# A change to a kernel

A Trainium2 kernel in raw Bass. Each change is traced through the code before it is run; then its result is given, and at the end why.

## The inputs

From the reference program:

~~~python
kernel_name = 'mk_gnn_resnorm_d4_gnn_r8_6d6cba'
~~~

The reference program's inputs, by name, type and shape:

~~~text
x: float32 [6250, 128]
src: int32 [106250]
dst: int32 [106250]
edge_attr_16: float32 [106250, 16]
edge_attr_4: float32 [106250, 4]
edge_attr_64: float32 [106250, 64]
node_vec1: float32 [6250, 1]
L0_gnn_Wl0: float32 [128, 256]
L0_gnn_bl0: float32 [256]
L0_gnn_Wr0: float32 [128, 256]
L0_gnn_g0: float32 [256]
L0_gnn_b0: float32 [256]
L0_gnn_Wl1: float32 [256, 256]
L0_gnn_bl1: float32 [256]
L0_gnn_Wr1: float32 [256, 256]
L0_gnn_g1: float32 [256]
L0_gnn_b1: float32 [256]
L0_gnn_Wp: float32 [256, 128]
L0_gnn_bp: float32 [128]
L2_gnn_W_sc0: float32 [32, 32]
L2_gnn_W_sc1: float32 [32, 32]
L2_gnn_W_l1_0: float32 [32, 32]
L2_gnn_W_l1_1: float32 [32, 32]
L2_gnn_W_fc1: float32 [64, 64]
L2_gnn_W_fc2: float32 [64, 128]
L2_gnn_W_l2_A0: float32 [32, 32]
L2_gnn_W_l2_B0: float32 [32, 32]
L2_gnn_W_l2_C1: float32 [32, 32]
L2_gnn_W_l2_D1: float32 [32, 32]
L2_gnn_W_l3_A: float32 [32, 1]
L2_gnn_W_l3_B: float32 [32, 1]
L3_gnn_W_ep: float32 [16, 16]
L3_gnn_b_ep: float32 [16]
L3_gnn_W_lin: float32 [128, 128]
L3_gnn_W_edge: float32 [16, 128]
L3_gnn_att_src: float32 [4, 32]
L3_gnn_att_dst: float32 [4, 32]
L3_gnn_att_edge: float32 [4, 32]
L3_gnn_bias: float32 [128]
L3_gnn_ln_g: float32 [128]
L3_gnn_ln_b: float32 [128]
~~~

## The kernel

This version passes the check below. Parts that the changes do not touch are left out, as marked.

~~~python
from contextlib import ExitStack
import numpy as np
import concourse.bass as bass
from concourse import mybir
F32 = mybir.dt.float32
I32 = mybir.dt.int32
I16 = mybir.dt.int16
BF16 = mybir.dt.bfloat16
ALU = mybir.AluOpType
ACT = mybir.ActivationFunctionType
AX_X = mybir.AxisListType.X
P = 128
# ... lines 13 to 15 left out
TILES = -(-N // P)
NP = TILES * P
ETILES = -(-E // P)
U = 8
LAG = 3
BUFS = 4
SIDE = 2 * P + 16
# ... lines 23 to 25 left out
BODIES = -(-ETILES // U)
# ... lines 27 to 31 left out
HID = 256
CH = 448
# ... lines 34 to 37 left out
G = 7
GROUPS = TILES // G
XW = 132
HW = 136
HR = HW + D
# ... lines 43 to 45 left out
NT = TILES + 1
# ... lines 47 to 51 left out
CHUNKS = tuple((g, n, min(n + 4, UPTO[g])) for g in range(NG) for n in range(PART[g].start, PART[g].stop, 4))
# ... lines 53 to 67 left out
    def __init__(self, eng, sem, base=0, took=None):
        self.eng, self.sem, self.base, self.n, self.took = eng, sem, base, 0, took
    def put(self, ins):
        ins.then_inc(self.sem, 1)
        self.n += 1
        return ins
# ... lines 74 to 80 left out
def build(nc, a, out):
    ctx = ExitStack()
    def dram(name, shape, dt=F32):
        return nc.dram_tensor(name, shape, dt).ap()
    with ctx:
        def sb(name, shape, dt=F32, where=ctx):
            return where.enter_context(nc.sbuf_tensor(name, shape, dt))
# ... lines 88 to 94 stand in the diff
            "x1": dram("x1_tab", (NP, XW)),
            "fx": dram("fx_tab", (NP, FW)),
            "h": dram("h_tab", (NP, HR)),
            "own": dram("own_tab", (NP, HR)),
        }
        s = {
            "srcS": sb("srcS", [P, STEPS], I32),
# ... lines 102 to 106 left out
            "tileT": sb("tileT", [1, WINDOWS], I32),
            "groupT": sb("groupT", [1, NT], I32),
            "trips": sb("trips", [1, 1], I32),
            "src8": sb("src8x", [P, U], I32),
            "dst8": sb("dst8x", [P, U]),
            "work8": sb("work8x", [P, 4, U]),
            "iota": sb("iota", [P, P]),
# ... lines 114 to 117 left out
            "ones_h": sb("ones_h", [P, P], BF16),
            "tri": sb("tri", [P, P], BF16),
# ... lines 120 to 126 stand in the diff
            "eptr": sb("eptr", [P, TILES]),
            "base": sb("base", [P, 1]),
            "span_deg": sb("span_deg", [P, TILES]),
            "span_at": sb("span_at", [P, 2, TILES], I32),
            "span_src": sb("span_src", [P, TILES, SPAN + 2 * NG + 2], I32),
            "tile_max": sb("tile_max", [1, TILES]),
            "turns": sb("turns", [1, 2, 8], I32),
            "spans": sb("spans", [1, 1], I32),
            "plan": sb("plan", [P, TILES]),
            "plan_q": sb("plan_q", [1, 4, 8]),
            "plan_i": sb("plan_i", [1, 2, 8], I32),
            "reload": sb("reload", [1, 1], I32),
            "reload_at": sb("reload_at", [P, 1], I32),
# ... lines 140 to 147 left out
def broadcast(ap, shape, axis):
    return ap.unsqueeze(axis).broadcast_to(shape)
def one_hot(dve, s, onehot, columns, half):
    four = [P, 4, P]
    return dve.tensor_tensor(onehot[:, 4 * half:4 * half + 4], broadcast(s["iota"][:], four, 1),
                             broadcast(columns, four, 2), ALU.is_equal)
def window_tile(dve, s, w):
    return dve.value_load(s["tileT"][0:1, w:w + 1] if isinstance(w, int) else s["tileT"][0:1, bass.ds(w, 1)],
# ... lines 156 to 161 left out
def window_edges(dve, do, s, e, src_ready):
# ... lines 163 to 165 left out
    dve.tensor_copy(s["src8"][:], s["srcS"][:, bass.ds(at, U)]).then_inc(src_ready, 1)
# ... lines 167 to 175 left out
def setup(nc, a, t, s):
    B = BODIES
    with ExitStack() as ctx:
        def sb(name, shape, dt=F32):
            return ctx.enter_context(nc.sbuf_tensor(name, shape, dt))
        sem = Semaphores(nc, ctx, "su_")
# ... lines 182 to 185 left out
        more_i, more, upto, before = sb("more_i", [P, B], I32), sb("more", [P, B]), sb("upto", [P, B]), sb("before", [P, B])
        low, junk, picked = sb("low", [P, B]), sb("junk", [P, 4, B]), sb("picked", [P, B])
# ... lines 188 to 195 left out
        ps = ctx.enter_context(nc.psum_tensor("su_ps", [P, 512], F32))
# ... lines 197 to 200 left out
        def _(sp):
            sp.dma_start(dst_i[:], a["dst"]).then_inc(dst_in, 16)
            sp.dma_start(ends_i[:, 0], a["first"].partition_broadcast(P)).then_inc(ends_in, 16)
            sp.dma_start(ends_i[:, 1], a["last"].partition_broadcast(P)).then_inc(ends_in, 16)
# ... lines 205 to 207 left out
        def _(pool):
            pool.iota(part_i[:], pattern=[[0, 1]], base=0, channel_multiplier=1).then_inc(iotas, 1)
            pool.iota(iota_i[:], pattern=[[1, P]], base=0, channel_multiplier=0).then_inc(iotas, 1)
            pool.iota(node_i[:], pattern=[[P, TILES]], base=0, channel_multiplier=1).then_inc(iotas, 1)
# ... lines 212 to 223 left out
            do.put(dve.tensor_copy(s["iota"][:], iota_i[:]))
            do.put(dve.tensor_scalar(part8_i[:], part_i[:], 4, None, ALU.logical_shift_right))
            do.put(dve.tensor_copy(s["sval"][:, :, 0], node_i[:]))
# ... lines 227 to 250 left out
            do(dve.tensor_scalar(picked[:], s["iota"][:, 0:B], col[:, 0:1], None, ALU.is_equal))
# ... lines 252 to 283 left out
class LayerNorm:
    def __init__(self, ctx, nc, new_sem, name):
        sb = lambda n, shape: ctx.enter_context(nc.sbuf_tensor(f"{name}_ln_{n}", shape, F32))
        sem = lambda n: new_sem(f"ln_{n}")
        self.stats, self.mv = sb("stats", [P, G, 6]), sb("mv", [P, G, 2])
        self.var, self.std, self.junk = sb("var", [P, G]), sb("std", [P, G]), sb("junk", [P, D])
        self.own, self.var_ready, self.std_ready = sem("own"), sem("var_ready"), sem("std_ready")
        self.free, self.ready, self.took = sem("free"), sem("ready"), sem("took")
    def scalar(self, act):
        with act.Fori(0, GROUPS) as g:
            self.scalar_group(act, g)
    def scalar_group(self, act, g):
        act.wait_ge(self.var_ready, g + 1)
        act.activation(self.std[:], self.var[:], ACT.Sqrt).then_inc(self.std_ready, 1)
    def vector(self, dve, v, out, sumsq=False):
        with dve.Fori(0, GROUPS) as g:
            self.group(dve, g, v, out, sumsq)
    def group(self, dve, g, v, out, sumsq=False):
        per_group = 3 * G + 1 + G * sumsq
        do = Chain(dve, self.own, g * per_group)
        rows = [v[:, bass.ds(g * G + u, 1)].rearrange("p o d -> p (o d)") for u in range(G)]
        for u in range(G):
            do.put(dve.bn_stats(self.stats[:, u], rows[u]))
        do.sync()
        dve.sem_inc(self.took, 1)
        for u in range(G):
            do.put(dve.bn_aggr(self.mv[:, u], self.stats[:, u]))
        do.sync()
        dve.tensor_scalar(self.var[:], self.mv[:, :, 1], 1e-5, None, ALU.add).then_inc(self.var_ready, 1)
        dve.wait_ge(self.std_ready, g + 1)
        do(dve.reciprocal(self.var[:], self.std[:]))
        dve.wait_ge(self.free, g + 1)
        for u in range(G):
            do.put(dve.tensor_scalar(out(g, u)[:, 0:D], rows[u], self.mv[:, u, 0:1], self.var[:, u:u + 1],
                                     ALU.subtract, ALU.mult))
        do.sync()
        if sumsq:
            for u in range(G):
                do(dve.tensor_tensor_reduce(out=self.junk[:], in0=out(g, u)[:, 0:D], in1=out(g, u)[:, 0:D],
                                            scale=1.0, scalar=0.0, op0=ALU.mult, op1=ALU.add,
                                            accum_out=out(g, u)[:, D:D + 1]))
        dve.sem_inc(self.ready, 1)
        assert do.n == per_group
# ... lines 327 to 336 left out
def sage_first(nc, a, t, s):
    PRE = 4
    with ExitStack() as ctx:
        def sb(name, shape, dt=F32):
            return ctx.enter_context(nc.sbuf_tensor(f"s0_{name}", shape, dt))
        sem = Semaphores(nc, ctx, "s0_")
        ps = ctx.enter_context(nc.psum_tensor("s0_ps", [P, 8, 512], F32))
        agg, degs = sb("agg", [P, NT, P]), sb("degs", [P, NT])
# ... lines 345 to 348 left out
        es = sb("es", [P, BUFS, SIDE])
# ... lines 350 to 379 left out
        e4_ready = sem("e4_ready")
        h_psum, h_ready, w_psum, w_ready = sem("h_psum"), sem("h_ready"), sem("w_psum"), sem("w_ready")
# ... lines 382 to 392 left out
        def _(sp):
            for b in range(AHEAD):
                sp.dma_start(es[:, b], a["side64"][:, b * SIDE:(b + 1) * SIDE]).then_inc(es_in[b], 16)
# ... lines 396 to 419 left out
            for u in range(G):
                sp.wait_ge(stored[u], 16 * GROUPS)
            sp.wait_ge(h0_out, 16 * GROUPS)
            sp.wait_ge(rc_out, 16)
            for b in range(BUFS):
                sp.wait_ge(erow_out[b], 16 * len(range(b, BODIES, BUFS)))
                sp.wait_ge(ea_in[b], 16 * len(range(b, BODIES + AHEAD, BUFS)))
                sp.wait_ge(es_in[b], 16 * len(range(b, BODIES + AHEAD, BUFS)))
                sp.wait_ge(w_out[b], 16 * len(range(b, BODIES, BUFS)))
        @block.gpsimd
        def _(pool):
            for n in range(U * LAST):
                if n % 4 == 0 and n >= SLOTS:
                    pool.wait_ge(step_done, n + 4 - SLOTS)
                pool.indirect_dma_start(rows[:, n % SLOTS, :], None, a["x"],
                                        bass.IndirectOffsetOnAxis(ap=s["srcS"][:, n:n + 1], axis=0)).then_inc(gathered[n % SLOTS], 16)
            with pool.Fori(0, window_trips(pool, s)) as e:
# ... lines 437 to 440 left out
                for u in range(U):
                    pool.indirect_dma_start(rows[:, U + u, :], None, a["x"],
                                            bass.IndirectOffsetOnAxis(ap=s["src8"][:, u:u + 1], axis=0)).then_inc(gathered[U + u], 16)
        @block.scalar
        def _(act):
# ... lines 446 to 454 left out
            for k in range(BODIES):
                h, nxt = k % BUFS, (k + AHEAD) % BUFS
                act.wait_ge(h_psum, k + 1)
# ... lines 458 to 467 left out
                act.wait_ge(e4_ready, k + 1)
# ... lines 469 to 473 left out
                act.dma_start(es[:, nxt], a["side64"][:, (k + AHEAD) * SIDE:(k + AHEAD + 1) * SIDE]).then_inc(es_in[nxt], 16)
# ... lines 475 to 485 left out
        def _(pe):
# ... lines 487 to 503 left out
            for k in range(BODIES):
# ... lines 505 to 509 left out
                pe.matmul(ps[:, 5, 0:2 * P], w1d[:], es[:, h, 0:2 * P], start=True, stop=True).then_inc(h_psum, 1)
# ... lines 511 to 517 left out
                for n in range(2):
                    last = pe.matmul(ps[:, 7, 2 * n * P:(2 * n + 2) * P], hT[:, n * P:(n + 1) * P], w2d[:],
                                     start=True, stop=True)
                last.then_inc(w_psum, 1)
# ... lines 522 to 542 left out
            for n in range(TILES):
                if n >= 4:
                    pe.wait_ge(summed, n - 3)
                pe.matmul(ps[:, n % 4, 0:HID], agg[:, n], wl[:], start=True, stop=True).then_inc(dense_ready, 1)
        @block.vector
        def _(dve):
# ... lines 549 to 574 left out
                    dve.scalar_tensor_tensor(parted[:, j], s["iota"][:], s["rem"][:, col], ps[:, bank, 0:P], op,
                                             ALU.mult).then_inc(added, 1)
# ... lines 577 to 579 left out
            def side(k):
# ... lines 581 to 586 left out
                dve.tensor_copy(wrow[:, h, :, D:WW],
                                es[:, h, 2 * P:SIDE].rearrange("p (n f) -> p n f", n=WB)).then_inc(e4_ready, 1)
# ... lines 589 to 647 left out
def sage_second(nc, a, t, s):
    PAIRS = -(-TILES // 2)
    QUADS4 = -(-TILES // 4)
    with ExitStack() as ctx:
        def sb(name, shape, dt=F32):
            return ctx.enter_context(nc.sbuf_tensor(f"s1_{name}", shape, dt))
        sem = Semaphores(nc, ctx, "s1_")
        ps = ctx.enter_context(nc.psum_tensor("s1_ps", [P, 8, 512], F32))
        yT = sb("yT", [P, 2, NP])
        rcb = sb("rcb", [P, NP])
        agg = sb("agg", [P, 2, NT * P])
        rows = sb("rows", [P, SLOTS, 3 * HID], BF16)
        onehot = sb("onehot", [P, U, P], BF16)
        es = sb("es", [P, BUFS, SIDE])
# ... lines 662 to 674 left out
        bp = sb("bp", [1, D])
        bias = onehot[:, 0:2].rearrange("p u n -> p (u n)").bitcast(F32)
# ... lines 677 to 685 stand in the diff
        stats = cum[:].rearrange("p a b -> p (a b)").bitcast(F32)[:, 0:2 * NCH * 6].rearrange("p (f c s) -> p f c s", f=2, s=6)
        spare = s["span_src"][:].rearrange("p t k -> p (t k)").bitcast(F32)
        sign = spare[0:1, 0:2 * CH].rearrange("o (c n) -> o c n", c=2)
        half0 = spare[:, 2 * CH:3 * CH]
# ... lines 690 to 695 stand in the diff
        onehot_ready, step_done, added, agg_zero = sem("onehot_ready"), sem("step_done"), sem("added"), sem("agg_zero")
        swept, x_src, x_own, x_free, took = sem("swept"), sem("x_src"), sem("x_own"), sem("x_free"), sem("took")
        es_in = [sem(f"es_in{b}_") for b in range(BUFS)]
        w_out = [sem(f"w_out{b}_") for b in range(BUFS)]
        e4_ready = sem("e4_ready")
        h_psum, h_ready, w_psum, w_ready = sem("h_psum"), sem("h_ready"), sem("w_psum"), sem("w_ready")
# ... lines 702 to 705 left out
                                                                sem("const_psum"), sem("w_scaled"))
        sign_ready, pre_psum, pre_ready = sem("sign_ready"), sem("pre_psum"), sem("pre_ready")
# ... lines 708 to 715 stand in the diff
                                                               sem("projected"), sem("staged"))
        x_in = [sem(f"x_in{u}_") for u in range(G)]
        x1_out = sem("x1_out")
# ... lines 719 to 723 left out
        HIST = TURN + QUADS4 + 2
        CONST = TURN + PAIRS + 4
# ... lines 726 to 734 stand in the diff
            sp.wait_ge(w1d_zero, 2)
            side_weights(sp, a, w1d, w2d, w_in)
            def load_h(n):
# ... lines 738 to 744 stand in the diff
            for n, name in enumerate(("bl1", "g1", "b1", "g0", "b0")):
                sp.dma_start(vecs[:, n], a["L0_gnn_" + name].rearrange("(f p) -> p f", p=P),
# ... lines 747 to 751 left out
                sp.wait_ge(turned, n // 2 - 1)
                load_h(n)
# ... lines 754 to 771 stand in the diff
                sp.wait_ge(w_out[b], 16 * len(range(b, BODIES, BUFS)))
# ... lines 773 to 778 stand in the diff
                                        bass.IndirectOffsetOnAxis(ap=s["srcS"][:, n:n + 1], axis=0)).then_inc(gathered[n % SLOTS], 16)
            with pool.Fori(0, window_trips(pool, s)) as e:
# ... lines 781 to 783 left out
                pool.sem_inc(took, 1)
# ... lines 785 to 801 stand in the diff
                           scale=0.0).then_inc(agg_zero, 1)
            for k in range(BODIES):
                h, nxt, j = k % BUFS, (k + AHEAD) % BUFS, k - TURN
                act.wait_ge(h_psum, k + 1)
# ... lines 806 to 811 left out
                if 0 <= j < PAIRS:
                    wide = min(256, NP - 256 * j)
# ... lines 814 to 830 left out
                act.wait_ge(e4_ready, k + 1)
                act.dma_start(t["w"][:, (BODIES + k) * (WB * WW):(BODIES + k + 1) * (WB * WW)],
                              wrow[:, h].rearrange("p n f -> p (n f)")).then_inc(w_out[h], 16)
                n = BODIES + k + AHEAD
                act.dma_start(es[:, nxt], a["side64"][:, n * SIDE:(n + 1) * SIDE]).then_inc(es_in[nxt], 16)
            act.sem_inc(pre_ready, 1)
            for n in range(2 * NCH):
                act.wait_ge(sum_ready, n + 1)
                act.activation(yT[:, n % 2, chunk(n // 2)], yT[:, n % 2, chunk(n // 2)], ACT.Relu,
# ... lines 840 to 846 stand in the diff
            def step(bank, slot, u):
                for f in range(2):
                    for part in range(3):
                        at = part * HID + f * P
                        last = pe.matmul(ps[:, 2 * bank + f, 0:P], rows[:, slot, at:at + P], onehot[:, u],
                                         start=(u == 0 and part == 0), stop=(u == U - 1 and part == 2))
                last.then_inc(step_done, 1)
# ... lines 854 to 865 left out
            def turn_pair(j):
                pe.wait_ge(yT_ready, j)
                for m in range(2):
                    n = 2 * j + m
                    if n < TILES:
                        pe.wait_ge(hin_in[n % 4], 16 * (n // 4) + 16)
                        for f in range(2):
                            last = pe.transpose(ps[:, 6, 256 * f + P * m:256 * f + P * m + P], hin[:, n % 4, half(f)], s["ident"][:])
                last.then_inc(turned, 1)
# ... lines 875 to 882 left out
            for k in range(BODIES):
# ... lines 884 to 886 left out
                pe.matmul(ps[:, 5, 0:2 * P], w1d[:], es[:, h, 0:2 * P], start=True, stop=True).then_inc(h_psum, 1)
# ... lines 888 to 890 left out
                for n in range(2):
                    last = pe.matmul(ps[:, 7, 2 * n * P:(2 * n + 2) * P], hT[:, n * P:(n + 1) * P], w2d[:],
                                     start=True, stop=True)
                last.then_inc(w_psum, 1)
                if 0 <= k - TURN < PAIRS:
                    turn_pair(k - TURN)
                if k == HIST:
# ... lines 898 to 900 left out
                    pe.matmul(ps[:, 4, P:P + TILES], s["ones"][:], cumdeg[:], start=False, stop=True).then_inc(hist_ready, 1)
                if k == CONST:
# ... lines 903 to 907 left out
                    for m in range(2):
                        last = pe.matmul(ps[0:1, 6, 256:256 + HID], shift[:, m:m + 1], wl[:, m], start=(m == 0), stop=(m == 1))
                    last.then_inc(const_psum, 1)
# ... lines 911 to 914 left out
                if k >= PLACE and (k - PLACE) % 2 == 0 and (k - PLACE) // 2 < QUADS4:
# ... lines 916 to 918 left out
                    for m in range(many):
                        place = ps[:, 4, m * P:(m + 1) * P]
# ... lines 921 to 926 stand in the diff
                for u in range(U):
# ... lines 928 to 934 left out
            for n in range(2 * NCH):
# ... lines 936 to 940 left out
                for k in range(2):
                    last = pe.matmul(ps[:, n % 4, 0:CH], wl[:, k, half(f)], agg[:, k, chunk(c)], start=(k == 0), stop=(k == 1))
                last.then_inc(dense_ready, 1)
            pe.wait_ge(wps_ready, 1)
            for k in range(2):
                last = pe.matmul(ps[0:1, 7, 0:D], shift[:, k:k + 1], wp[:, k], start=(k == 0), stop=(k == 1))
            last.then_inc(bias_psum, 1)
            pe.wait_ge(bias_ready, 1)
            pe.matmul(ps[:, 7, D:2 * D], s["ones"][0:1, :], bp[:], start=True, stop=True).then_inc(bias_psum, 1)
            for n in range(TILES):
                if n >= G:
                    pe.wait_ge(staged, n - G + 1)
                for f in range(2):
                    last = pe.matmul(ps[:, n % G, 0:D], yT[:, f, n * P:(n + 1) * P], wps[:, f], start=(f == 0), stop=(f == 1))
                last.then_inc(projected, 1)
        @block.vector
        def _(dve):
# ... lines 958 to 969 left out
                    dve.scalar_tensor_tensor(parted[:, :, j], broadcast(s["iota"][:], [P, 2, P], 1), s["rem"][:, col],
                                             ps[:, 2 * bank:2 * bank + 2, 0:P], op, ALU.mult).then_inc(added, 1)
# ... lines 972 to 977 left out
                do(dve.tensor_tensor(oh[:, 0:many], broadcast(s["iota"][:], wide, 1),
                                     broadcast(key[:, 4 * b:4 * b + many], wide, 2), ALU.is_equal))
# ... lines 980 to 985 left out
            def side(k):
# ... lines 987 to 1030 left out
                if k == HIST + 1:
                    dve.wait_ge(hist_ready, 1)
                    do.put(dve.tensor_copy(tot, ps[:, 4, 0:P]))
                    do.put(dve.tensor_copy(s["sval"][:, :, 1], ps[:, 4, P:P + TILES]))
                    do.put(dve.tensor_copy(s["sval"][:, :, 2], s["deg"][:]))
# ... lines 1036 to 1045 left out
                if k > PLACE and (k - PLACE) % 2 == 1 and b < QUADS4:
                    many = min(4, TILES - 4 * b)
                    dve.wait_ge(place_ready, b + 1)
                    do(dve.tensor_tensor(junk[:, 0:many * P].rearrange("p (t k) -> p t k", k=P),
                                         ps[:, 4, 0:many * P].rearrange("p (t k) -> p t k", k=P), broadcast(start, [P, many, P], 1), ALU.add))
                    do(dve.tensor_tensor(junk[:, 0:many * P], junk[:, 0:many * P], oh[:, 0:many].rearrange("p t k -> p (t k)"), ALU.mult))
# ... lines 1052 to 1058 stand in the diff
            def weights(k):
                h, i = k % BUFS, k // BUFS
# ... lines 1061 to 1063 left out
                dve.tensor_copy(wrow[:, h, :, D:WW],
                                es[:, h, 2 * P:SIDE].rearrange("p (n f) -> p n f", n=WB)).then_inc(e4_ready, 1)
# ... lines 1066 to 1081 left out
            with dve.Fori(0, window_trips(dve, s)) as e:
# ... lines 1083 to 1088 left out
                dve.sem_inc(x_free, 1)
                add(tile, bass.ds(e + LAST, 1), LAST % 2, 3 * e + 3 * LAST)
# ... lines 1091 to 1096 stand in the diff
            def tally(n):
                f, c = n % 2, n // 2
# ... lines 1099 to 1126 left out
            dve.wait_ge(bias_psum, 1)
            do(dve.tensor_tensor(bp[:], bp[:], ps[0:1, 7, 0:D], ALU.add))
# ... lines 1129 to 1159 stand in the diff
    do(dve.tensor_reduce(q[:, 0, 0:1], s["tile_max"][:], AX_X, ALU.max))
    do(dve.tensor_scalar(q[:, 0, 0:1], q[:, 0, 0:1], float(SPAN - 1), 1.0 / SPAN, ALU.add, ALU.mult))
    do(dve.tensor_scalar(q[:, 0, 0:1], q[:, 0, 0:1], 0.5 / SPAN - 0.5, magic, ALU.add, ALU.add))
    do(dve.tensor_scalar(q[:, 0, 0:1], q[:, 0, 0:1], -magic, 1.0, ALU.add, ALU.max))
    do(dve.tensor_copy(s["spans"][:], q[:, 0, 0:1]))
def plan_span(dve, do, s):
    q, qi, base = s["plan_q"], s["plan_i"], s["base"]
    do(dve.tensor_scalar(s["span_deg"][:], s["sdeg"][:], base[:], 0.0, ALU.subtract, ALU.max))
    do.put(dve.tensor_scalar(s["span_deg"][:], s["span_deg"][:], float(SPAN), None, ALU.min))
    do(dve.tensor_scalar(s["plan"][:], s["eptr"][:], base[:], float(EBP - SPAN), ALU.add, ALU.min))
    do.put(dve.tensor_copy(s["span_at"][:, 0], s["plan"][:]))
    do.put(dve.tensor_scalar(s["span_at"][:, 1], s["plan"][:], float(EF), None, ALU.mult))
    for g in range(NG):
        do.put(dve.tensor_reduce(q[:, 0, g:g + 1], s["tile_max"][:, PART[g]], AX_X, ALU.max))
    do.sync()
    do(dve.tensor_scalar(q[:, 0, 0:NG], q[:, 0, 0:NG], base[0:1], 0.0, ALU.subtract, ALU.max))
    do(dve.tensor_scalar(q[:, 0, 0:NG], q[:, 0, 0:NG], float(SPAN), 1.0, ALU.min, ALU.add))
    do(dve.tensor_copy(qi[:, 0, 0:NG], q[:, 0, 0:NG]))
    do(dve.tensor_scalar(qi[:, 1, 0:NG], qi[:, 0, 0:NG], 1, None, ALU.logical_shift_right))
    do(dve.tensor_copy(q[:, 1, 0:NG], qi[:, 1, 0:NG]))
    do(dve.tensor_scalar(q[:, 1, 0:NG], q[:, 1, 0:NG], 1.0, None, ALU.max))
    for g in range(NG - 2, -1, -1):
        do(dve.scalar_tensor_tensor(q[:, 1, g:g + 1], q[:, 1, g + 1:g + 2], 1.0, q[:, 1, g:g + 1], ALU.add, ALU.max))
    do(dve.tensor_tensor(q[:, 2, 0:NG], q[:, 2, 0:NG], q[:, 3, 0:NG], ALU.add))
    do.put(dve.tensor_copy(s["turns"][:, 1, 0:NG], q[:, 2, 0:NG]))
    do.put(dve.tensor_copy(s["turns"][:, 0, 0:NG], q[:, 1, 0:NG]))
    do(dve.tensor_copy(q[:, 3, 0:NG], q[:, 1, 0:NG]))
# ... lines 1187 to 1190 left out
    do(dve.tensor_reduce(q[:, 0, 0:1], s["tile_max"][:], AX_X, ALU.max))
# ... lines 1192 to 1195 left out
def reload_spans(pool, s, into, which, gather, copied, landed, took):
    count = pool.value_load(s["reload"][0:1, 0:1], min_val=1, max_val=TILES)
    with pool.Fori(0, count) as n:
        pool.tensor_copy(s["reload_at"][:], s["span_at"][:, which, bass.ds(n, 1)]).then_inc(copied, 1)
# ... lines 1200 to 1222 left out
def moebius(nc, a, t, s):
    EPS = 1e-7
    NC = len(CHUNKS)
    with ExitStack() as ctx:
        def sb(name, shape, dt=F32):
            return ctx.enter_context(nc.sbuf_tensor(f"mb_{name}", shape, dt))
        sem = Semaphores(nc, ctx, "mb_")
        xd = sb("xd", [P, TILES, XW])
# ... lines 1231 to 1237 left out
        ps = ctx.enter_context(nc.psum_tensor("mb_ps", [P, 8, 512], F32))
# ... lines 1239 to 1241 left out
        junk = prod[:].rearrange("p a b w d -> p (a b w) d")
# ... lines 1243 to 1258 left out
        again = sb("again", [P, SPAN], I32)
        nodes_in = sem("nodes_in")
# ... lines 1261 to 1279 left out
        block = ctx.enter_context(nc.Block())
# ... lines 1281 to 1286 stand in the diff
            for d in range(3):
# ... lines 1288 to 1290 left out
            with sp.Fori(0, span_count(sp, s)) as c:
# ... lines 1292 to 1296 left out
                sp.sem_inc(go, 1)
# ... lines 1298 to 1306 stand in the diff
                        for r in range(2):
                            pool.wait_ge(idx_ready[r], b + 1)
                            pool.sem_inc(took, 1)
                            for g in range(p + 1):
                                pool.wait_ge(scaled_ready, b * (2 * NC) + (r * NC + CHUNKS_TO[g]))
                                pool.sem_inc(took, 1)
                                for n in range(PART[g].start, PART[g].stop):
                                    pool.indirect_dma_start(rows[:, r, n, :], None, t["x1"],
                                                            bass.IndirectOffsetOnAxis(ap=idx[:, r, n:n + 1], axis=0)
# ... lines 1316 to 1319 left out
                reload_spans(pool, s, lambda n: (s["span_src"][:, bass.ds(n, 1), 0:SPAN].rearrange("p o k -> p (o k)"), again[:]), 0,
                             lambda: pool.indirect_dma_start(again[:], None, a["src"].rearrange("(e o) -> e o", o=1),
                                                             bass.IndirectOffsetOnAxis(ap=s["reload_at"][:, 0:1], axis=0)),
                             r_copied, r_landed, took)
                pool.sem_inc(src_ready, 1)
            for n in range(TILES):
                g, u = n // G, n % G
                if u == 0:
                    pool.wait_ge(row_ready, TILES if g + 1 == GROUPS else n + G)
                pool.indirect_dma_start(t["fx"][:, :], bass.IndirectOffsetOnAxis(ap=s["perm"][:, n:n + 1], axis=0),
                                        stage[:, g % RING * G + u, :], None).then_inc(scattered[g % RING], 16)
            for k in range(RING):
                pool.wait_ge(scattered[k], 16 * G * len(range(k, GROUPS, RING)))
        @block.scalar
        def _(act):
            with act.Fori(0, span_count(act, s)) as c:
# ... lines 1336 to 1338 left out
                for r in range(2):
                    act.copy(idx[:, r, :], s["span_src"][:, :, r]).then_inc(idx_ready[r], 1)
# ... lines 1341 to 1409 left out
        def _(pe):
            pe.wait_ge(w_in, 16 * 8)
            def turn(g):
                for u in range(G):
# ... lines 1414 to 1416 left out
                    last = pe.transpose(ps[:, 2 * (g % 2) + u // 4, P * (u % 4):P * (u % 4) + P],
                                        stage[:, g % RING * G + u, D:2 * D], s["ident"][:])
                    if u in (3, G - 1):
                        last.then_inc(turned, 1)
# ... lines 1421 to 1428 left out
            for g in range(GROUPS):
# ... lines 1430 to 1432 left out
        def _(dve):
# ... lines 1434 to 1438 left out
            do.put(dve.tensor_scalar(wscale[:], s["sattr"][:], 1.0 / 32.0 ** 0.5, None, ALU.mult))
# ... lines 1440 to 1446 stand in the diff
                dve.sem_clear(own)
                do = Chain(dve, own)
                for c in range(many):
# ... lines 1450 to 1453 left out
                    for k, other in enumerate((xd, fold)):
# ... lines 1455 to 1466 left out
                xs2, y2 = rows[:, r, 0:T, D], xd[:, 0:T, D]
                dve.tensor_scalar(valid, s["span_deg"][:, 0:T], s["iota"][:, bass.ds(2 * b + r, 1)], None, ALU.is_gt)
# ... lines 1469 to 1531 left out
            for n in range(TILES):
                dve.scalar_tensor_tensor(fold[:, n], xd[:, n, 0:D], cz[:, 0, n:n + 1], fold[:, n], ALU.mult, ALU.add).then_inc(moved, 1)
            do(dve.tensor_scalar(rdeg[:], s["sdeg"][:], 1.0, None, ALU.max))
# ... lines 1535 to 1613 left out
def equivariant(nc, a, t, s):
    MC = 320
    with ExitStack() as ctx:
        def sb(name, shape, dt=F32):
            return ctx.enter_context(nc.sbuf_tensor(f"eq_{name}", shape, dt))
        sem = Semaphores(nc, ctx, "eq_")
        ps = ctx.enter_context(nc.psum_tensor("eq_ps", [P, 8, 512], F32))
        acc = sb("acc", [P, NT, MC])
        cc, x2 = acc, acc[:, :, D:2 * D]
        attr = sb("attr", [P, TILES])
# ... lines 1624 to 1636 left out
        ln = LayerNorm(ctx, nc, sem, "eq")
# ... lines 1638 to 1652 left out
        def _(sp):
# ... lines 1654 to 1657 left out
            sp.sem_inc(ln.free, 1)
# ... lines 1659 to 1675 left out
            with sp.Fori(0, window_trips(sp, s)) as e:
                sp.wait_ge(w_free, e + 1)
                sp.sem_inc(sp_took, 1)
                group = window_group(sp, s, e)
# ... lines 1680 to 1687 left out
            rows_out = t["h"].rearrange("(g u p) f -> g p u f", p=P, u=G)[:, :, :, HW:HR]
            with sp.Fori(0, GROUPS) as g:
                sp.wait_ge(ln.ready, g + 1)
                sp.dma_start(rows_out[bass.ds(g, 1)].rearrange("o p u f -> (o p) u f"), xout[:]).then_inc(stored, 16)
                sp.wait_ge(stored, 16 * g + 16)
                sp.sem_inc(ln.free, 1)
        @block.gpsimd
        def _(pool):
            features = t["fx"].rearrange("n f -> (n f)").rearrange("(e o) -> e o", o=1)
            for n in range(U * LAST):
# ... lines 1698 to 1700 left out
                pool.indirect_dma_start(frow[:, n % SLOTS, :], None, features,
                                        bass.IndirectOffsetOnAxis(ap=s["srcS"][:, n:n + 1], axis=0)).then_inc(gathered[n % SLOTS], 16)
            with pool.Fori(0, window_trips(pool, s)) as e:
# ... lines 1704 to 1707 left out
                for u in range(U):
                    pool.indirect_dma_start(frow[:, U + u, :], None, features,
                                            bass.IndirectOffsetOnAxis(ap=s["src8"][:, u:u + 1], axis=0)).then_inc(gathered[U + u], 16)
# ... lines 1711 to 1715 left out
        def _(act):
            def scale(r):
                for u in range(4):
                    for f in range(4):
                        lo = 0 if f == 0 else 64
                        last = act.activation(pb[:, r % 2, u, f].rearrange("p c w -> p (c w)"), wrow[:, r, u, lo:lo + 64],
                                              ACT.Copy, scale=wrow[:, r, u, D + f:D + f + 1])
                last.then_inc(pb_ready, 1)
# ... lines 1724 to 1743 left out
        def _(pe):
            def quad(bank, h):
                for u in range(4):
                    last = pe.matmul(ps[:, bank, 0:MC], onehot[:, 4 * h + u], msg[:, h, u], start=(h == 0 and u == 0),
                                     stop=(h == 1 and u == 3))
                last.then_inc(step_done, 1)
# ... lines 1750 to 1762 left out
            def second(n):
# ... lines 1764 to 1766 left out
                for k in range(3):
                    rows = 64 if k == 2 else P
                    last = pe.matmul(ps[:, 6 + n % 2, 0:D + 1], mt[0:rows, n % 2, k], m2[0:rows, k], start=(k == 0), stop=(k == 2))
                last.then_inc(c_psum, 1)
            pe.wait_ge(swept, 1)
            pe.wait_ge(m2_ready, 1)
            for n in range(TILES):
                if n >= 2:
                    pe.wait_ge(mt_ready, n - 1)
                for k in range(3):
                    cols = 64 if k == 2 else P
                    last = pe.transpose(ps[0:cols, 4 + n % 2, k * P:(k + 1) * P], acc[:, n, k * P:k * P + cols], s["ident"][:])
                last.then_inc(mt_psum, 1)
# ... lines 1780 to 1783 left out
        def _(dve):
# ... lines 1785 to 1895 left out
            dve.wait_ge(x_in, 16 * (2 + GROUPS))
# ... lines 1897 to 1903 left out
def gat(nc, a, t, s, out):
    NEG = 0.2
    heads, cols = 4, D // 4
    with ExitStack() as ctx:
        def sb(name, shape, dt=F32):
            return ctx.enter_context(nc.sbuf_tensor(f"gt_{name}", shape, dt))
        sem = Semaphores(nc, ctx, "gt_")
        ps = ctx.enter_context(nc.psum_tensor("gt_ps", [P, 8, 512], F32))
# ... lines 1912 to 1922 left out
        spare = s["span_src"][:].rearrange("p t k -> p (t k)").bitcast(F32)
# ... lines 1924 to 1934 left out
        xt_psum, xt_ready, h_psum, h_ready = sem("xt_psum"), sem("xt_ready"), sem("h_psum"), sem("h_ready")
        w_ready, h_out, own_out, nodes_in = sem("w_ready"), sem("h_out"), sem("own_out"), sem("nodes_in")
# ... lines 1937 to 1951 left out
        def _(sp):
# ... lines 1953 to 1964 left out
            sp.dma_start(own_row[:], t["own"].rearrange("(t p) f -> p t f", p=P)).then_inc(nodes_in, 16)
# ... lines 1966 to 2058 left out
        def _(pe):
            pe.wait_ge(x_in, 16)
            def project(n):
# ... lines 2062 to 2064 left out
                pe.matmul(ps[:, 2 + n % 2, 0:HW], xt[:, n % 2], wc[:], start=True, stop=True).then_inc(h_psum, 1)
# ... lines 2066 to 2075 left out
        def _(dve):
# ... lines 2077 to 2083 left out
            def project(n):
                dve.wait_ge(h_psum, n + 1)
                dve.tensor_copy(hrow[:, n], ps[:, 2 + n % 2, 0:HW]).then_inc(h_ready, 1)
            for n in range(TILES):
                dve.wait_ge(xt_psum, n + 1)
                if n >= 2:
                    dve.wait_ge(h_psum, n - 1)
# ... lines 2091 to 2098 left out
            do(dve.tensor_scalar(rdeg[:], s["sdeg"][:], 1.0, None, ALU.max))
            do(dve.reciprocal(rdeg[:], rdeg[:]))
            by_head = "p u (h c) -> p u h c"
            last = [c for c, x in enumerate(CHUNKS) if c + 1 == len(CHUNKS) or CHUNKS[c + 1][0] != x[0]]
# ... lines 2103 to 2154 left out
            dve.wait_ge(nodes_in, 16)
# ... lines 2156 to 2273 left out
~~~

## The check

Each version is built for the chip and then run in the instruction-level simulator with its race detector on. The run must end, and the outputs must be finite and agree with the reference within bounds. A version can fail by a data race, a semaphore race, a deadlock, NaN or inf, wrong values, a read of memory that it has not written, or a refusal by the build. The simulator fills memory that was never written with NaN and refuses most reads of bytes that still belong to an earlier tile. The race detector takes semaphore waits and drains, with what follows from them, as order. Queue order serves between TensorE's matmuls and transposes, except in the row-tile case below; on another engine it does not order a compute instruction's write after an earlier compute instruction's read, whatever the distance. It also counts as data races, when nothing orders them, two engines on one PSUM bank and 32-partition quadrant, reads included; two matmuls from different row tiles of one tiling mode into one bank and quadrant; and two Pool instructions in which different Q7 cores both read or both write the same 16 partitions, the cores being counted from each operand's start partition. A wait on an engine's compute instruction covers its earlier compute instructions. Most reads of SBUF or PSUM bytes last written under another tensor's name are refused, padding included.

## Change 1, to the kernel above

~~~diff
--- before.py
+++ after.py
@@ -88,7 +88,7 @@
         t = {
             "rc": dram("rc_tab", (NP,)),
             "h0": dram("h0_tab", (NP, HID)),
-            "srt": dram("sorted_nodes", (NP, 4), I32),
+            "x1s": dram("x1_sorted", (NP, XW)),
             "edge": dram("edge_tab", (EBP * EF,)),
             "w": dram("w_tab", (P, WTILES * WW)),
             "ys": dram("y_split", (NP, 3 * HID), BF16),
@@ -120,7 +120,7 @@
             "tri_f": sb("tri_f", [P, P]),
             "deg": sb("deg", [P, TILES]),
             "rank": sb("rank_i", [P, TILES], I32),
-            "sval": sb("sval", [P, TILES, 4], I32),
+            "sval": sb("sval", [P, TILES, 4]),
             "perm": sb("perm", [P, TILES], I32),
             "sattr": sb("sattr", [P, TILES]),
             "sdeg": sb("sdeg", [P, TILES]),
@@ -677,9 +677,8 @@
         xin = hin[:].rearrange("p a b -> p (a b)")[:, 0:G * D].rearrange("p (u d) -> p u d", d=D)
         v = agg[:, 0, 0:NP].rearrange("p (t d) -> p t d", d=D)
         ln = LayerNorm(ctx, nc, sem, "sage")
-        x1 = agg[:, 1, 0:G * XW].rearrange("p (u d) -> p u d", d=XW)
-        sback = es[:, 3, 0:4 * TILES].rearrange("p (t f) -> p t f", f=4).bitcast(I32)
-        dmax = es[:, 3, 4 * TILES:5 * TILES]
+        x1 = agg[:, 1, 0:2 * G * XW].rearrange("p (r u d) -> p r u d", r=2, d=XW)
+        dmax = s["plan"]
         oh = sb("oh", [P, 4, P], BF16)
         cum = sb("cum", [P, 5, P], BF16)
         wps = oh[:].rearrange("p a b -> p (a b)").bitcast(F32).rearrange("p (f d) -> p f d", f=2)
@@ -690,6 +689,8 @@
         junk = spare[:, 3 * CH:3 * CH + 4 * P]
         tot, start = (spare[:, 3 * CH + n * P:3 * CH + (n + 1) * P] for n in (4, 5))
         parted = spare[:, 2304:2304 + 4 * P].rearrange("p (k j n) -> p k j n", k=2, j=2)
+        placed = spare[:, 2304 + 4 * P:2304 + 4 * P + 2 * 4 * TILES].rearrange("p (r f t) -> p r f t", r=2, f=4)
+        place_hot = junk[:, 0:2 * P].rearrange("p (r n) -> p r n", r=2)
         key, cumdeg, rank = (spare[:, 3 * CH + 6 * P + n * TILES:3 * CH + 6 * P + (n + 1) * TILES] for n in range(3))
         setup_in, w_in, w1d_zero = sem("setup_in"), sem("w_in"), sem("w1d_zero")
         gathered = [sem(f"gathered{u}_") for u in range(SLOTS)]
@@ -708,8 +709,9 @@
         cum_ready, hist_ready, place_in, place_ready, place_free = (sem("cum_ready"), sem("hist_ready"), sem("place_in"),
                                                                     sem("place_ready"), sem("place_free"))
         attr_in = sem("attr_in")
-        rank_ready, sorted_out, sorted_in = sem("rank_ready"), sem("sorted_out"), sem("sorted_in")
+        rank_ready, placed_ready, placed_done = sem("rank_ready"), sem("placed_ready"), sem("placed_done")
         deg_ready, dmax_ready, plan_ready, span_in = sem("deg_ready"), sem("dmax_ready"), sem("plan_ready"), sem("span_in")
+        span_free, x1s_out = sem("span_free"), sem("x1s_out")
         mean_ready, dense_ready, sum_ready, relu_ready = (sem("mean_ready"), sem("dense_ready"), sem("sum_ready"),
                                                           sem("relu_ready"))
         wps_ready, bias_psum, bias_ready, projected, staged = (sem("wps_ready"), sem("bias_psum"), sem("bias_ready"),
@@ -726,9 +728,11 @@
         OWN = CONST + 3
         PLACE = OWN + 1
         PLACED = PLACE + 2 * QUADS4 + 1
+        SORT = PLACED + 1
+        SORTED = SORT + -(-TILES // 2)
         @block.sync
         def _(sp):
-            sp.sem_inc(ln.free, 1)
+            sp.sem_inc(ln.free, 2)
             for b in range(AHEAD):
                 n = BODIES + b
                 sp.dma_start(es[:, b], a["side64"][:, n * SIDE:(n + 1) * SIDE]).then_inc(es_in[b], 16)
@@ -738,7 +742,7 @@
                 sp.dma_start(hin[:, n % 4], t["h0"][n * P:(n + 1) * P, :]).then_inc(hin_in[n % 4], 16)
             for n in range(4):
                 load_h(n)
-            sp.dma_start(s["sval"][:].bitcast(F32)[:, :, 3:4], a["attr"].rearrange("(t p) o -> p t o", p=P),
+            sp.dma_start(s["sval"][:, :, 3:4], a["attr"].rearrange("(t p) o -> p t o", p=P),
                          allow_slow_non_contiguous=True).then_inc(attr_in, 16)
             sp.dma_start(wl[:], a["L0_gnn_Wl1"].rearrange("(k p) n -> p k n", p=P)).then_inc(setup_in, 16)
             sp.dma_start(wr[:], a["L0_gnn_Wr1"].rearrange("(k p) n -> p k n", p=P)).then_inc(setup_in, 16)
@@ -754,18 +758,15 @@
             sp.wait_ge(turned, PAIRS)
             for n in range(G):
                 sp.dma_start(xin[:, n], a["x"][n * P:(n + 1) * P, :]).then_inc(x_in[n], 16)
-            sp.wait_ge(sorted_out, 16 * TILES)
-            sp.wait_ge(h_psum, BODIES)
-            sp.wait_ge(e4_ready, BODIES)
-            sp.dma_start(sback, t["srt"].rearrange("(t p) f -> p t f", p=P)).then_inc(sorted_in, 16)
             for n in range(G, TILES):
                 sp.wait_ge(staged, n - G + 1)
                 sp.dma_start(xin[:, n % G], a["x"][n * P:(n + 1) * P, :]).then_inc(x_in[n % G], 16)
             rows_out = t["x1"].rearrange("(g u p) f -> g p u f", p=P, u=G)
-            with sp.Fori(0, GROUPS) as g:
+            for g in range(GROUPS):
                 sp.wait_ge(ln.ready, g + 1)
-                sp.dma_start(rows_out[bass.ds(g, 1)].rearrange("o p u f -> (o p) u f"), x1).then_inc(x1_out, 16)
+                sp.dma_start(rows_out[g], x1[:, g % 2]).then_inc(x1_out, 16)
                 sp.wait_ge(x1_out, 16 * g + 16)
+                sp.wait_ge(x1s_out, 16 * G * (g + 1))
                 sp.sem_inc(ln.free, 1)
             for b in range(BUFS):
                 sp.wait_ge(es_in[b], 16 * len(range(b, BODIES + AHEAD, BUFS)))
@@ -773,6 +774,9 @@
         @block.gpsimd
         def _(pool):
             for n in range(U * LAST):
+                if n == U * (SORTED + 4):
+                    pool.wait_ge(deg_ready, 1)
+                    pool.partition_all_reduce(dmax[:], s["sdeg"][:], P, bass.bass_isa.ReduceOp.max).then_inc(dmax_ready, 1)
                 if n % 4 == 0 and n >= SLOTS:
                     pool.wait_ge(step_done, n + 4 - SLOTS)
                 pool.indirect_dma_start(rows[:, n % SLOTS, :], None, t["ys"],
@@ -785,17 +789,17 @@
                 for u in range(U):
                     pool.indirect_dma_start(rows[:, U + u, :], None, t["ys"],
                                             bass.IndirectOffsetOnAxis(ap=s["src8"][:, u:u + 1], axis=0)).then_inc(gathered[U + u], 16)
-            pool.wait_ge(rank_ready, 1)
-            pool.wait_ge(attr_in, 16)
-            for n in range(TILES):
-                pool.indirect_dma_start(t["srt"][:, :], bass.IndirectOffsetOnAxis(ap=s["rank"][:, n:n + 1], axis=0),
-                                        s["sval"][:, n, :], None).then_inc(sorted_out, 16)
-            pool.wait_ge(deg_ready, 1)
-            pool.partition_all_reduce(dmax, s["sdeg"][:], P, bass.bass_isa.ReduceOp.max).then_inc(dmax_ready, 1)
             pool.wait_ge(plan_ready, 1)
+            pool.wait_ge(span_free, 1)
             for n in range(TILES):
                 span_sources(pool, a, s, n).then_inc(span_in, 16)
+            for n in range(TILES):
+                if n % G == 0:
+                    pool.wait_ge(ln.ready, n // G + 1)
+                pool.indirect_dma_start(t["x1s"][:, :], bass.IndirectOffsetOnAxis(ap=s["rank"][:, n:n + 1], axis=0),
+                                        x1[:, n // G % 2, n % G, :], None).then_inc(x1s_out, 16)
             pool.wait_ge(span_in, 16 * TILES)
+            pool.wait_ge(x1s_out, 16 * TILES)
         @block.scalar
         def _(act):
             act.activation(agg[:].rearrange("p f n -> p (f n)"), s["ones"][:, 0:1].broadcast_to([P, 2 * NT * P]), ACT.Copy,
@@ -840,7 +844,8 @@
                                bias=cvec[:, n % 2:n % 2 + 1]).then_inc(relu_ready, 1)
             act.wait_ge(var_ready, 2)
             act.activation(scale[:], scale[:], ACT.Sqrt).then_inc(std_ready, 1)
-            ln.scalar(act)
+            for g in range(GROUPS):
+                ln.scalar_group(act, g)
         @block.tensor
         def _(pe):
             pe.wait_ge(w_in, 160)
@@ -921,6 +926,11 @@
                         pe.matmul(place, s["ones_h"][:], cum[:, m], start=True, stop=False)
                         last = pe.matmul(place, s["tri"][:], oh[:, m], start=False, stop=True)
                     last.then_inc(place_ready, 1)
+                for n in range(2 * (k - SORT), 2 * (k - SORT) + 2):
+                    if 0 <= n < TILES:
+                        pe.wait_ge(placed_ready, n + 1)
+                        pe.matmul(ps[:, 4, 0:4 * TILES], place_hot[:, n % 2], placed[:, n % 2].rearrange("p f t -> p (f t)"),
+                                  start=(n == 0), stop=(n == TILES - 1)).then_inc(placed_done, 1)
                 steps(k, 4, 8)
             with pe.Fori(0, window_trips(pe, s)) as e:
                 pe.wait_ge(added, 3 * e + (3 * (LAST - 1) + 2))
@@ -1052,7 +1062,33 @@
                     do(dve.tensor_reduce(rank[:, 4 * b:4 * b + many], junk[:, 0:many * P].rearrange("p (t k) -> p t k", k=P), AX_X, ALU.add))
                 if k == PLACED:
                     do(dve.tensor_copy(s["rank"][:], rank[:]))
-                    dve.sem_inc(rank_ready, 1)
+                    do.put(dve.tensor_scalar(s["perm"][:], s["rank"][:], P - 1, None, ALU.bitwise_and))
+                    do(dve.tensor_scalar(s["span_at"][:, 0], s["rank"][:], 7, None, ALU.logical_shift_right))
+                    do.put(dve.tensor_copy(key, s["perm"][:]))
+                    do(dve.tensor_copy(cumdeg, s["span_at"][:, 0]))
+                    dve.wait_ge(attr_in, 16)
+                for n in range(2 * (k - SORT), 2 * (k - SORT) + 2):
+                    if 0 <= n < TILES:
+                        if n >= 2:
+                            dve.wait_ge(placed_done, n - 1)
+                        dve.tensor_scalar(place_hot[:, n % 2], s["iota"][:], key[:, n:n + 1], None, ALU.is_equal)
+                        for f in range(4):
+                            last = dve.tensor_scalar(placed[:, n % 2, f], s["iota"][:, 0:TILES], cumdeg[:, n:n + 1],
+                                                     s["sval"][:, n, f:f + 1], ALU.is_equal, ALU.mult)
+                        last.then_inc(placed_ready, 1)
+                if k == SORTED:
+                    dve.wait_ge(placed_done, TILES)
+                    do.put(dve.tensor_copy(s["perm"][:], ps[:, 4, 0:TILES]))
+                    do.put(dve.tensor_copy(s["eptr"][:], ps[:, 4, TILES:2 * TILES]))
+                    do.put(dve.tensor_copy(s["sattr"][:], ps[:, 4, 3 * TILES:4 * TILES]))
+                    do(dve.tensor_copy(s["sdeg"][:], ps[:, 4, 2 * TILES:3 * TILES]))
+                    dve.sem_inc(deg_ready, 1)
+                if k == SORTED + 7:
+                    dve.wait_ge(dmax_ready, 1)
+                    do(dve.tensor_copy(s["tile_max"][:], dmax[0:1, :]))
+                    count_spans(dve, do, s)
+                    plan_span(dve, do, s)
+                    dve.sem_inc(plan_ready, 1)
             one_hots(0)
             one_hots(1)
             dve.wait_ge(agg_zero, 1)
@@ -1091,6 +1127,7 @@
                 window_edges(dve, chain, s, e + 1, x_src)
             dve.wait_ge(added, window_trips(dve, s) * 3 + 3 * LAST)
             dve.sem_inc(swept, 1)
+            dve.memset(s["span_src"][:], 0).then_inc(span_free, 1)
             def mean(c):
                 dve.tensor_tensor(agg[:, :, chunk(c)], agg[:, :, chunk(c)], broadcast(rcb[:, chunk(c)], [P, 2, CH], 1),
                                   ALU.mult).then_inc(mean_ready, 1)
@@ -1129,31 +1166,15 @@
             dve.sem_inc(bias_ready, 1)
             dve.wait_ge(bias_psum, 2)
             do(dve.tensor_copy(bias, ps[:, 7, D:2 * D]))
-            do.put(dve.memset(s["span_src"][:], 0))
-            def order():
-                dve.wait_ge(sorted_in, 16)
-                do.put(dve.tensor_copy(s["perm"][:], sback[:, :, 0]))
-                do.put(dve.tensor_copy(s["eptr"][:], sback[:, :, 1]))
-                do.put(dve.tensor_copy(s["sattr"][:], sback.bitcast(F32)[:, :, 3]))
-                do(dve.tensor_copy(s["sdeg"][:], sback[:, :, 2]))
-                dve.sem_inc(deg_ready, 1)
-            def plan():
-                dve.wait_ge(dmax_ready, 1)
-                do(dve.tensor_copy(s["tile_max"][:], dmax[0:1, :]))
-                count_spans(dve, do, s)
-                plan_span(dve, do, s)
-                dve.sem_inc(plan_ready, 1)
-            order()
             for n in range(TILES):
                 dve.wait_ge(projected, n + 1)
                 dve.wait_ge(x_in[n % G], 16 * (n // G + 1))
                 do(dve.tensor_tensor(v[:, n], ps[:, n % G, 0:D], bias, ALU.add))
                 dve.scalar_tensor_tensor(v[:, n], v[:, n], 0.0, xin[:, n % G], ALU.max, ALU.add).then_inc(staged, 1)
-                if n == G:
-                    plan()
             dve.memset(x1, 0.0).then_inc(staged, 1)
             dve.wait_ge(staged, TILES + 1)
-            ln.vector(dve, v, lambda g, u: x1[:, u], sumsq=True)
+            for g in range(GROUPS):
+                ln.group(dve, g, v, lambda g, u: x1[:, g % 2, u], sumsq=True)
 def count_spans(dve, do, s):
     q = s["plan_q"]
     magic = 1.5 * 2.0 ** 23
@@ -1281,6 +1302,7 @@
         @block.sync
         def _(sp):
             sp.sem_inc(scaled_ready, 2 * NC)
+            sp.dma_start(xd[:], t["x1s"].rearrange("(t p) f -> p t f", p=P)).then_inc(nodes_in, 16)
             sp.wait_ge(w_zero, 1)
             sp.dma_start(m1[0:32, 0:32], a["L2_gnn_W_l1_0"]).then_inc(w_in, 16)
             sp.dma_start(m1[0:32, P:P + 32], a["L2_gnn_W_sc0"]).then_inc(w_in, 16)
@@ -1298,9 +1320,6 @@
         @block.gpsimd
         def _(pool):
             pool.sem_inc(src_ready, 1)
-            for n in range(TILES):
-                pool.indirect_dma_start(xd[:, n, :], None, t["x1"],
-                                        bass.IndirectOffsetOnAxis(ap=s["perm"][:, n:n + 1], axis=0)).then_inc(nodes_in, 16)
             with pool.Fori(0, span_count(pool, s)) as c:
                 for p, lo, hi in phases(turn_counts(pool, s)):
                     with pool.Fori(lo, hi) as b:
@@ -1440,7 +1459,7 @@
             do.put(dve.memset(fold[:], 0.0))
             do.put(dve.memset(cz[:], 0.0))
             do(dve.memset(n2[:], 0.0))
-            dve.wait_ge(nodes_in, 16 * TILES)
+            dve.wait_ge(nodes_in, 16)
             def turn(p, b, r):
                 T = UPTO[p]
                 many = CHUNKS_TO[p]
~~~

### Trace

1. The hunks, in order.
- Table dict: `srt` becomes `x1s`, DRAM (NP, XW) F32.
- `sval` becomes F32.
- sage_second views: `x1` becomes two slots `[P, 2, G, XW]` in `agg[:, 1]`; `sback` is removed; `dmax` becomes `s["plan"]`.
- New views `placed` and `place_hot` inside `spare` (`span_src`).
- Semaphores: `sorted_out` and `sorted_in` go; `placed_ready`, `placed_done`, `span_free`, `x1s_out` arrive.
- Constants SORT and SORTED; `ln.free` is seeded with 2.
- sp: the attr DMA has no bitcast; the `sback` load is removed; the store loop is unrolled with a wait on `x1s_out`.
- pool: the all-reduce moves into the gather loop; the scatter of `sval` is replaced by a scatter of `x1` into `x1s`.
- act: the Sqrt groups are unrolled.
- pe: placing matmuls into `ps[:, 4, 0:4 * TILES]`.
- dve: sort and plan inside the bodies; the `span_src` memset moves to just after the sweep; unrolled LayerNorm.
- moebius: one DMA of `x1s` into `xd` replaces TILES gathers, and the wait becomes 16.

2. `sval` dtype. Setup writes column 0 with `tensor_copy(s["sval"][:, :, 0], node_i[:])`, which converts to F32. HIST+1 writes columns 1 and 2; the attr DMA writes column 3 and DVE waits `attr_in` at PLACED. The readers use `s["sval"][:, n, f:f + 1]` as F32 pointer scalars. All four columns are written before SORT = PLACED+1, so this closes.

3. Key split. `perm = rank & 127` and `span_at[:, 0] = rank >> 7` are I32 to I32, then copied to `key` and `cumdeg` in F32. The producers are closed by `do(...)` on the second of each pair. With rank 300, key is 44 and tile 2; `place_hot` is one at column 44 and `placed[f]` has the value at column 2. The matmul `place_hot.T @ placed` puts value f of that node at partition 44, column f*TILES+2. Over n = 0..TILES-1 with `start=(n == 0)`, each cell gets one nonzero term. The orientation is right.

4. Buffers of the placing loop. At n=0 and 1 DVE writes slots 0 and 1 and increments `placed_ready`; the wait on the last instruction covers the earlier ones. At n=2 it waits `placed_done >= 1`, so matmul 0 has read slot 0. At n=3 it waits 2. Is a cycle possible, DVE in body k waiting for PE in body k? For n=2(k-SORT)+1 the wait is `placed_done >= 2(k-SORT)`, all from PE's earlier bodies. It closes.

5. Bank 4. DVE's last reads of placement results are at PLACE+2*QUADS4-1, before PLACED. PE's first new matmul waits `placed_ready >= 1`, a later DVE increment, so those reads are ordered. DVE reads bank 4 at SORTED after `placed_done >= TILES`. No printed PE line uses bank 4 after it; the omitted lines may touch it, and nothing shown says so.

6. The all-reduce. Pool at n = U*(SORTED+4) waits `deg_ready`, given at k=SORTED. Gathers up to body SORTED+3 are issued already, so PE and DVE can reach SORTED without the stalled ones. DVE waits `dmax_ready` at SORTED+7, after Pool has had its signal. `s["plan"]` is written by Pool and copied to `tile_max` before `plan_span` overwrites `plan`. No deadlock from the printed lines; whether SORTED+7 fits within the loop depends on N and E, which are left out.

7. Moved memset. `dve.memset(s["span_src"][:], 0)` follows `wait_ge(added, ...)`, so `parted` is finished. `place_hot` and `placed` are finished through `placed_done`. `sign` and `half0` also lie there; their readers are in omitted lines. `pre_ready`'s `sem_inc` comes at the end of act's bodies, which suggests that these views serve the bodies, but that is not visible. Span DMAs wait on `plan_ready` and `span_free`.

8. The two-slot `x1`. `memset(x1, 0.0)` sets the whole view and DVE waits `staged >= TILES + 1`; by then `projected` has reached TILES, after the dense matmuls that read `agg`. Padding columns are written. Group g writes slot g % 2 after `free >= g + 1`. With `free` = 2 at the start, groups 0 and 1 both run without any store having finished. Group 2 needs 3, which sp gives after its g=0 waits.

9. The count of `x1s_out`. Pool issues for n=0..6 after `ln.ready >= 1`, and for n=7..13 after `ln.ready >= 2`, each with `.then_inc(x1s_out, 16)`. There is no wait in Pool between the two groups other than `ln.ready`. Of `free`, DVE's increment of `ready` to 2 needs only `free >= 2`, which is seeded. So group 1's seven scatters can be in flight with group 0's seven, on one semaphore.

10. sp at g=0 runs `sp.wait_ge(x1s_out, 16 * G * (g + 1))`, that is 112. Can only group 0's increments reach 112? No: up to 224 are in flight, and a mixture of both groups gives 112. The Trainium skill's DMA page states that two DMAs in flight sharing one semaphore let the wait for the earlier pass before it has landed, and that DMAs through one queue are not ordered in completion. Does anything else hold group 1's scatters behind this wait? `wait_ge(x1_out, 16)` concerns sp's own store only. Nothing closes it.

11. Consequence. Early passage increments `ln.free` to 3, and group 2 then writes slot 0 while a scatter of group 0 may still read it. The same holds for g=1 against group 2's scatters. The last waits, `16 * TILES` in Pool and on sp at the last g, are totals and are sound. Contrast `scattered[g % RING]` in moebius, one semaphore per slot, and `stored` in equivariant, waited for before the next group can start. `x1_out` is safe since sp waits before each next store.

12. moebius. `xd` is loaded from `x1s` after Pool's total wait; ranks are a permutation, so all NP rows are written. One DMA on `nodes_in` matches the 16. Closed.

13. Weighing. The certain fault is step 10: a wait of 112 that increments of two unordered groups of DMAs can meet, present on any schedule because the seed of 2 lets both groups go. The data race on `x1` slot 0 follows from that wait, so it is second. The moved memset and the loop bounds remain open only through unseen lines. The forecast is a semaphore race on `x1s_out` at sp's first store group.

Verdict before the run: it fails with a semaphore race (chance of passing: 12 in 100).

### Result

The version failed with a semaphore race.

~~~text
SemaphoreRace: SP (I-14061) waits for semaphore $176 s1_x1s_out >= 112, which can be met by Pool (I-16976) (incremented it to 16), Pool (I-16979) (incremented it to 32), Pool (I-16982) (incremented it to 48), Pool (I-16985) (incremented it to 64), Pool (I-16988) (incremented it to 80), Pool (I-16991) (incremented it to 96), Pool (I-16994) (incremented it to 112) and also by Pool (I-16998) (incremented it to 128), Pool (I-17001) (incremented it to 144), Pool (I-17004) (incremented it to 160), Pool (I-17007) (incremented it to 176), Pool (I-17010) (incremented it to 192), Pool (I-17013) (incremented it to 208), Pool (I-17016) (incremented it to 224): on hardware the wait may pass after either. [cut]
~~~

## Trying a fix

Step 10 found this fault: the SP wait of 112 on `s1_x1s_out` can be met by Pool's first seven scatters, 16 to 112, and also by the next seven, 128 to 224. The printed message is cut there. Each `x1` slot needs its own count.

~~~diff
--- before.py
+++ after.py
@@ -712,5 +712,6 @@
         rank_ready, placed_ready, placed_done = sem("rank_ready"), sem("placed_ready"), sem("placed_done")
         deg_ready, dmax_ready, plan_ready, span_in = sem("deg_ready"), sem("dmax_ready"), sem("plan_ready"), sem("span_in")
-        span_free, x1s_out = sem("span_free"), sem("x1s_out")
+        span_free = sem("span_free")
+        x1s_out = [sem(f"x1s_out{r}_") for r in range(2)]
         mean_ready, dense_ready, sum_ready, relu_ready = (sem("mean_ready"), sem("dense_ready"), sem("sum_ready"),
                                                           sem("relu_ready"))
@@ -767,5 +768,5 @@
                 sp.dma_start(rows_out[g], x1[:, g % 2]).then_inc(x1_out, 16)
                 sp.wait_ge(x1_out, 16 * g + 16)
-                sp.wait_ge(x1s_out, 16 * G * (g + 1))
+                sp.wait_ge(x1s_out[g % 2], 16 * G * (g // 2 + 1))
                 sp.sem_inc(ln.free, 1)
             for b in range(BUFS):
@@ -798,7 +799,8 @@
                     pool.wait_ge(ln.ready, n // G + 1)
                 pool.indirect_dma_start(t["x1s"][:, :], bass.IndirectOffsetOnAxis(ap=s["rank"][:, n:n + 1], axis=0),
-                                        x1[:, n // G % 2, n % G, :], None).then_inc(x1s_out, 16)
+                                        x1[:, n // G % 2, n % G, :], None).then_inc(x1s_out[n // G % 2], 16)
             pool.wait_ge(span_in, 16 * TILES)
-            pool.wait_ge(x1s_out, 16 * TILES)
+            for r in range(2):
+                pool.wait_ge(x1s_out[r], 16 * G * len(range(r, GROUPS, 2)))
         @block.scalar
         def _(act):
~~~

Group g + 2 shares a semaphore with group g, but its scatters need `ln.ready` at g + 3, hence `ln.free` at g + 3, which SP gives only after its wait for group g. The waits in Pool are totals per slot. One more semaphore is used, which likely fits. The remaining risk is the earlier `span_src` memset against left-out readers of `sign` and `half0`, or another race that this one hid. Chance of passing: 81 in 100.

The patched version passed the check.

The pass confirms that a count per `x1` slot removes the race, and it shows no second fault behind it; the patched version was not run on a chip. The patch cures the fault and gives up no overlap: groups 0 and 1 may still both be in flight. By the printed lines, seeding `ln.free` with 1 would also mend it, at the cost of that overlap (not run). That one more semaphore fits was a guess, borne out by the build.

## Why change 1 failed

The rule is that of the message: a wait must not be one that increments of a later group can meet in place of those it stands for, where that group is ordered neither after the wait nor after the increments that the wait counts. The Trainium skill's DMA page gives one semaphore per in-flight slot. Before the change `ln.free` was seeded with 1 and the only copy of `x1` was stored and waited for before the next group; the scatters of `sval` had a single wait for their total.

A chip would be exposed too: an early pass lets DVE write group 2 into slot 0 while a scatter still reads it (not run).

The trace in hindsight. Steps 9 and 10 decided it. Step 11 holds, its g=1 case included: group 2's scatters need `ln.free` at 3, which SP gives after its g=0 waits, so they can be in flight while SP waits for 224 at g=1. Step 5 is false where it says "No printed PE line uses bank 4 after it": the printed projection matmul writes `ps[:, n % G, 0:D]`, which with G = 7 is bank 4 at n = 4. That use is harmless, since PE reaches it only after `bias_ready`, which DVE gives after its copies at SORTED. The race on slot 0 that step 11 names goes with the repair. The pass of the patched version settles in the simulator the doubts left in steps 5, 6 and 7, on bank 4, the loop bounds and the moved memset, which rested on left-out lines.

To carry over. When a buffer fed to DMAs becomes two slots and its free count is seeded with 2, check that each slot's DMAs have their own completion semaphore, or that the next group's DMAs start only after the wait for the earlier group; otherwise a running total on one semaphore can be met by the next group's increments.
